# A change to a kernel

A Trainium2 kernel in raw Bass. Each change is traced through the code before it is run; then its result is given, and at the end why.

## The inputs

From the reference program:

~~~python
kernel_name = 'mk_gnn_ffn_d1_gnn_r8_648e0a'
~~~

The reference program's inputs, by name, type and shape:

~~~text
x: float32 [6250, 256]
src: int32 [106250]
dst: int32 [106250]
L0_gnn_Wq: float32 [256, 25]
L0_gnn_bq: float32 [25]
L0_gnn_Wk: float32 [256, 25]
L0_gnn_bk: float32 [25]
L0_ffn_gamma: float32 [256]
L0_ffn_beta: float32 [256]
L0_ffn_Wr: float32 [256, 8]
L0_ffn_br: float32 [8]
L0_ffn_W1: float32 [8, 256, 512]
L0_ffn_b1: float32 [8, 512]
L0_ffn_W2: float32 [8, 512, 256]
L0_ffn_b2: float32 [8, 256]
~~~

## The kernel

This version passes the check below. Parts that the changes do not touch are left out, as marked.

~~~python
import concourse.bass as bass
from concourse import mybir
from contextlib import ExitStack
F32 = mybir.dt.float32
BF16 = mybir.dt.bfloat16
I32 = mybir.dt.int32
I16 = mybir.dt.int16
U32 = mybir.dt.uint32
ALU = mybir.AluOpType
ACT = mybir.ActivationFunctionType
X_AXIS = mybir.AxisListType.X
AT_LEAST = "sem-ge"
P = 128
N = 6250
D = 256
S = 25
E_IN = 106250
NE = 8
H = 512
EPS = 1e-5
NT = -(-N // P)
LAST = N - (NT - 1) * P
CH = 7
NCH = NT // CH
CHROWS = CH * P
NULL_T = NT
NTX = NT + 1
PAD_DST = NT * P - 1
G = 4
GE = G * P
NG = -(-E_IN // GE)
GP = NG // 2
FULLP = E_IN // (2 * GE)
RESTE = E_IN - FULLP * 2 * GE
BAND = P // G
ROW = D + 1 + S
W1COLS = D + 1
XSLOTS = 8
ISLOTS = 8
AHEAD = 8
ICOLS = 80
ITEMS = P * ICOLS
TBITS = 64
BIG = 1e30
DK = 5.0
CAP = 6528
ST = 256
MROW = D + 4
XE_ROWS = NE * CAP
OUT_ROWS = N + ST
def build(nc, x, src, dst, Wq, bq, Wk, bk, gamma, beta, Wr, br, W1, b1, W2, b2, out):
    ctx = ExitStack()
    with ctx:
        def sb(name, shape, dt=F32):
            return ctx.enter_context(nc.sbuf_tensor(name, shape, dt))
        def sem(name):
            return ctx.enter_context(nc.semaphore(name))
        ctx.enter_context(nc.allow_non_contiguous_dma(reason="small columns of weights"))
        rows_dram = nc.dram_tensor("rows_dram", (NT * P, ROW), F32, kind="Internal").ap()
        item_dram = nc.dram_tensor("item_dram", (ITEMS,), I16, kind="Internal").ap()
        xe_dram = nc.dram_tensor("xe_dram", (XE_ROWS, MROW), F32, kind="Internal").ap()
# ... lines 62 to 65 left out
        dstcol = sb("dstcol", [P, NG, G])
        ident = sb("ident", [P, P])
        pen = sb("pen", [P, P], BF16)
# ... lines 69 to 75 left out
        vmask = sb("vmask", [P, 1])
        tail = sb("tail", [P, 2, MROW])
        wqk = sb("wqk", [P, 2, 2 * S])
        bqk = sb("bqk", [P, 2 * S])
        bkcol = sb("bkcol", [S, 1])
        wr = sb("wr", [P, 2, NE])
        brb = sb("brb", [P, NE])
        wrg = sb("wrg", [P, 2, NE])
        lbias = sb("lbias", [P, NE])
        betas = sb("betas", [P, 2, P])
        gcol = sb("gcol", [P, 2])
        bcol = sb("bcol", [P, 2])
        epsc = sb("epsc", [P, 2])
        arena_b = sb("arena_b", [P, 2 * NTX * P])
        kT = arena_b[:, 0:NTX * P]
        iota_n = arena_b[:, NTX * P:2 * NTX * P]
        w1s = arena_b[:, 0:2048].rearrange("p (e c h) -> p e c h", e=2, c=2)
        w2s = arena_b[:, 2048:4096].rearrange("p (e c d) -> p e c d", e=2, c=4)
        b2b = arena_b[:, 4096:6144].rearrange("p (e d) -> p e d", e=NE)
# ... lines 95 to 111 left out
        xlT = sb("xlT", [P, 2, 2, P])
# ... lines 113 to 129 left out
        ilist = sb("ilist", [ICOLS, P], I16)
        incl_i = sb("incl_i", [1, NG + 3], I32)
        idx = sb("idx", [P, ISLOTS, G], I32)
        kts = sb("kts", [S, P])
        qs = sb("qs", [P, G, BAND])
        qT = sb("qT", [BAND, G, P])
        mask = sb("mask", [P, 2, G, P], BF16)
        prob = sb("prob", [P, GE])
        probT = sb("probT", [P, GE])
        mx = sb("mx", [P, 1])
        mnew = sb("mnew", [P, 1])
        nbias = sb("nbias", [P, 2])
        mdiff = sb("mdiff", [P, 2])
        alpha = sb("alpha", [P, 2])
# ... lines 144 to 168 left out
        wtok = sb("wtok", [P, 2])
        tokB = sb("tokB", [P, 2], I32)
        b1e = sb("b1e", [P, 4])
        pb = [ctx.enter_context(nc.psum_tensor(f"pb{i}", [P, 512], F32)) for i in range(8)]
        score_bank = [pb[1], pb[4]]
        sums_bank = [pb[3], pb[5]]
        hidden_bank = [pb[1], pb[2], pb[5], pb[6]]
        s_cst = sem("s_cst"); s_zero = sem("s_zero"); s_wl = sem("s_wl"); s_x = sem("s_x")
        s_xf = [sem(f"s_xf{i}") for i in range(2)]; s_edge = sem("s_edge")
        s_id = sem("s_id"); s_iota = sem("s_iota"); s_grpd = sem("s_grpd"); s_gs = sem("s_gs")
# ... lines 179 to 181 left out
        s_st = sem("s_st"); s_mv = sem("s_mv"); s_ln = sem("s_ln"); s_rs = sem("s_rs"); s_xl = sem("s_xl")
        s_accw = sem("s_accw"); s_tp = sem("s_tp"); s_ev = sem("s_ev"); s_qk = sem("s_qk"); s_kt = sem("s_kt")
        s_qks = sem("s_qks"); s_q = sem("s_q"); s_m0 = sem("s_m0"); s_rw = sem("s_rw"); s_code = sem("s_code")
        s_it = sem("s_it")
        s_idx = [sem(f"s_idx{i}") for i in range(ISLOTS)]
        s_g = [sem(f"s_g{i}") for i in range(XSLOTS)]
        xg_free = sem("xg_free"); xg_ready = sem("xg_ready")
        s_qs = sem("s_qs"); s_qt = sem("s_qt"); s_qTs = sem("s_qTs"); s_kts = sem("s_kts"); s_mask = sem("s_mask")
        s_sc = sem("s_sc"); s_mx = sem("s_mx"); s_mn = sem("s_mn"); s_nb = sem("s_nb"); s_md = sem("s_md")
        s_ms = sem("s_ms"); s_p = sem("s_p"); s_al = sem("s_al"); s_pt = sem("s_pt"); s_pts = sem("s_pts")
        s_pv = sem("s_pv"); s_acc = sem("s_acc")
# ... lines 193 to 207 left out
        def col(ap, i, n=1):
            return ap[:, bass.ds(i, n)]
        item_words = item_row[:, :].bitcast(I32)
        def kept(eng, value, low, high):
            return eng.snap(eng.to_reg(value), donate=True, min_val=low, max_val=high)
        def item_reader(eng, k):
            words, known = {}, {}
            def field(j, shift, bits, high, scale=1):
                w = j // 2
                if w not in words:
                    words[w] = eng.value_load(item_words[0:1, bass.ds(k * 2 + w, 1)], min_val=0, max_val=2 ** 30 - 1)
                if (j, shift, bits) not in known:
                    value = (words[w] >> (16 * (j % 2) + shift)) & bits
                    known[j, shift, bits] = kept(eng, value * scale if scale > 1 else value, 0, high * scale)
                return known[j, shift, bits]
            return (lambda j: field(j, 0, TBITS - 1, NULL_T), lambda j: field(j, 6, 255, NG - 1),
                    lambda j: field(j, 6, XSLOTS - 1, XSLOTS - 1, scale=G))
        def quad_count(eng):
            return eng.value_load(incl_i[0:1, NG:NG + 1], min_val=NG // 4, max_val=NG * NT // 4)
        def last_quad(eng):
            return eng.value_load(incl_i[0:1, NG + 1:NG + 2], min_val=NG // 4 - 1, max_val=NG * NT // 4)
        def counter(eng, k):
            known = {}
            def number(j):
                if j not in known:
                    known[j] = 4 * k + j if isinstance(k, int) else eng.to_reg(k * 4 + j)
                return known[j]
            return number
        def expert_ends(eng, e):
            lo = eng.value_load(eend[0:1, bass.ds(e, 1)], min_val=0, max_val=NE * 25)
            hi = eng.value_load(eend[0:1, bass.ds(e + 1, 1)], min_val=1, max_val=NE * 25)
            return lo, hi
        def x_tiles(ap, lo, n):
            return ap[bass.ds(lo, n * P), :].rearrange("(t p) d -> p t d", p=P)
        @block.sync
        def _(sp):
# ... lines 244 to 269 left out
            def give_back(g, v):
                done = sp.value_load(incl_i[0:1, bass.ds(g, 1)], min_val=1, max_val=NG * NT)
                sp.wait_ge(s_pv, done)
                sp.sem_inc(xg_free, 1)
                sp.dma_start(idx[:, (v + AHEAD) % ISLOTS, :], srccol[:, bass.ds(g + AHEAD, 1), :].rearrange("p o g -> p (o g)"))\
                    .then_inc(s_idx[(v + AHEAD) % ISLOTS], 16)
            def load_x(c, b, last=False):
                if not last:
                    sp.dma_start(xr[:, b, :, :], x_tiles(x, c * CHROWS, CH)).then_inc(a_x[b], 16)
                else:
                    sp.dma_start(xr[:, b, 0:CH - 1, :], x_tiles(x, c * CHROWS, CH - 1)).then_inc(a_x[b], 16)
                    sp.dma_start(xr[0:LAST, b, CH - 1, :], x[(NT - 1) * P:N, :]).then_inc(a_x[b], 16)
# ... lines 282 to 285 left out
                for v in range(ISLOTS):
                    give_back(k * ISLOTS + v, v)
            n_items = kept(sp, quad_count(sp) * 4, NG, ITEMS)
            sp.wait_ge(s_acc, n_items + 1)
            sp.sem_inc(tk_s, 1)
            sp.wait_ge(s_qs, n_items + 3)
            sp.sem_inc(tk_s, 1)
            def store_x2(c, b, k, last=False):
                sp.wait_ge(a_x2, CH * (c + 1))
                if not last:
                    sp.dma_start(x_tiles(out, c * CHROWS, CH), xr[:, b, :, :]).then_inc(a_o[b], 16)
                else:
                    sp.dma_start(x_tiles(out, c * CHROWS, CH - 1), xr[:, b, 0:CH - 1, :]).then_inc(a_o[b], 16)
                    sp.dma_start(out[(NT - 1) * P:N, :], xr[0:LAST, b, CH - 1, :]).then_inc(a_o[b], 16)
# ... lines 300 to 348 left out
        def _(g):
            def cst(ins):
                ins.then_inc(s_cst, 1)
# ... lines 352 to 370 left out
            g.iota(itemidx[:, :], [[P, ICOLS]], base=0, channel_multiplier=1,
                   allow_small_or_imprecise_dtypes=True).then_inc(s_id, 1)
            g.iota(iota8[:, :], [[1, NE]], base=0, channel_multiplier=0,
                   allow_small_or_imprecise_dtypes=True).then_inc(s_id, 1)
            g.iota(ecap[:, :], [[CAP, NE]], base=0, channel_multiplier=0,
                   allow_small_or_imprecise_dtypes=True).then_inc(s_id, 1)
            g.iota(tok[:, :], [[P, NT]], base=0, channel_multiplier=1,
                   allow_small_or_imprecise_dtypes=True).then_inc(s_id, 1)
            g.memset(kT[:, NT * P:NTX * P], 0.0).then_inc(s_id, 1)
            g.memset(acc[:, NULL_T, :], 0.0).then_inc(s_id, 1)
            g.memset(m_all[:, NULL_T:NTX], 0.0).then_inc(s_id, 1)
            g.iota(iota_n, [[1, NTX * P]], base=0, channel_multiplier=0,
                   allow_small_or_imprecise_dtypes=True).then_inc(s_iota, 1)
            g.sem_inc(s_accw, 2)
            def keep(c, b):
                g.wait_ge(s_xl, CH * (c + 1))
                g.sem_inc(tk_g, 1)
                g.tensor_copy(acc[:, bass.ds(c * CH, CH), :], xlr[:, b, :, :]).then_inc(s_accw, 1)
# ... lines 389 to 416 left out
            def load_w(e, b):
                g.dma_start(w1s[:, b, :, :], W1[bass.ds(e, 1), :, :].rearrange("o (c p) h -> p (o c) h", p=P)).then_inc(b_w[b], 16)
                g.dma_start(w2s[:, b, :, :], W2[bass.ds(e, 1), :, :].rearrange("o (c p) d -> p (o c) d", p=P)).then_inc(b_w[b], 16)
            n_items = kept(g, quad_count(g) * 4, NG, ITEMS)
            g.wait_ge(s_acc, n_items + 1)
            g.sem_inc(tk_g, 1)
            load_w(0, 0)
            load_w(1, 1)
            def scatter(c, b, k, last=False):
                g.wait_ge(a_slot, c + 1)
                g.sem_inc(tk_g, 1)
                for u in range(CH):
                    n = LAST if last and u == CH - 1 else P
                    for r in range(2):
                        g.indirect_dma_start(
                            out=xe_dram[:, :], in_=rows[0:n, b, u, :], in_offset=None,
                            out_offset=bass.IndirectOffsetOnAxis(ap=slots[0:n, b, r, u:u + 1], axis=0))\
                            .then_inc(a_sc[b], 16)
# ... lines 435 to 442 left out
            def add_rows(e):
                lo, hi = expert_ends(g, e)
                with g.Fori(lo, hi) as i:
                    for k in range(2):
                        g.wait_ge(b_yb, i * 2 + k + 1)
                        g.sem_inc(tk_g, 1)
                        g.indirect_dma_start(
                            out=out[:, :], in_=ybuf[:, k, :], in_offset=None,
                            out_offset=bass.IndirectOffsetOnAxis(ap=tokB[:, k:k + 1], axis=0),
                            compute_op=ALU.add).then_inc(b_sc, 16)
                        g.wait_ge(b_sc, i * 32 + 16 * (k + 1))
                        g.sem_inc(b_t if k else tk_g, 1)
# ... lines 455 to 461 left out
        def _(v):
# ... lines 463 to 465 left out
            v.memset(qs[:, :, :], 0.0).then_inc(s_v0, 1)
            v.memset(xlr[:, :, :, D:W1COLS], 1.0).then_inc(s_v0, 1)
            v.memset(epsc[:, 0:1], EPS).then_inc(s_v0, 1)
            v.memset(epsc[:, 1:2], EPS * EPS).then_inc(s_v0, 1)
            v.memset(zero8[:, :], 0.0).then_inc(s_v0, 1)
            v.memset(asg[:, :, :], 0.0).then_inc(s_v0, 1)
            v.memset(eend[:, :], 0).then_inc(s_v0, 1)
            v.sem_inc(s_qks, 2)
            v.sem_inc(s_acc, 1)
            v.memset(stepw[:, :], 0.0).then_inc(s_v0, 1)
            v.memset(icode[:, :], 0.0).then_inc(s_v0, 1)
            v.wait_ge(s_edge, 64)
            for k in range(2):
                v.tensor_copy(rawf[0:GP, k, :], raw_i[0:GP, k, :]).then_inc(s_rawf, 1)
            v.wait_ge(s_rawf, 2)
            dg = rawf[0:GP, 1, :].rearrange("p (h n) -> p h n", h=2)
            v.tensor_reduce(gmin[0:GP, :], dg, axis=X_AXIS, op=ALU.min).then_inc(s_eng0, 1)
            v.tensor_reduce(gmax[0:GP, :], dg, axis=X_AXIS, op=ALU.max).then_inc(s_eng0, 1)
            v.wait_ge(s_eng0, 2)
            v.tensor_copy(ghl[0:GP, 0, :], gmax[0:GP, :]).then_inc(s_eng0, 1)
            v.tensor_copy(ghl[0:GP, 1, :], gmin[0:GP, :]).then_inc(s_eng0, 1)
            v.wait_ge(s_eng0, 4)
            v.tensor_scalar(ghl[0:GP, :, :], ghl[0:GP, :, :], 7, None, ALU.arith_shift_right).then_inc(s_eng0, 1)
            v.wait_ge(s_eng0, 5)
            v.tensor_copy(ghf[0:GP, 1, :], ghl[0:GP, 1, :]).then_inc(s_eng0, 1)
            v.tensor_tensor(ghf[0:GP, 0, :], ghl[0:GP, 0, :], ghl[0:GP, 1, :], ALU.subtract).then_inc(s_eng0, 1)
            v.wait_ge(s_eng0, 7)
            v.tensor_scalar(ghf[0:GP, 0, :], ghf[0:GP, 0, :], 1.0, None, ALU.add).then_inc(s_grp, 1)
            v.wait_ge(s_grp, 1)
            v.wait_ge(s_id, 13)
            for k in range(2):
                for h in range(2):
                    v.tensor_scalar(diag[0:GP, 2 * k + h, :], ident[0:GP, 0:GP], ghf[0:GP, k, h:h + 1], None, ALU.mult)\
                        .then_inc(s_grpd, 1)
            v.wait_ge(s_zero, 3)
            def node_tile(t):
                return acc[:, bass.ds(t, 1), 0:D].rearrange("p o d -> p (o d)")
            def statistics_0(c, b):
                for u in range(CH):
                    v.bn_stats(st[:, b, u, :], node_tile(c * CH + u)).then_inc(s_st, 1)
                v.wait_ge(s_st, CH * (c + 1))
                v.sem_inc(tk_v, 1)
                for u in range(CH):
                    v.bn_aggr(mv[:, b, u, :], st[:, b, u, :]).then_inc(s_mv, 1)
            def normalise_0(c, b):
                v.wait_ge(s_tp, CH * (c + 1))
                v.sem_inc(tk_v, 1)
                v.wait_ge(s_accw, c + 1)
                v.sem_inc(tk_v, 1)
                v.wait_ge(s_rs, c + 1)
                v.sem_inc(tk_v, 1)
                for u in range(CH):
                    v.tensor_scalar(xlr[:, b, u, 0:D], node_tile(c * CH + u), mv[:, b, u, 0:1], rstd[:, b, u:u + 1],
                                    ALU.subtract, ALU.mult).then_inc(s_xl, 1)
            def add_biases(c, b):
                made = CH * c + CH if isinstance(c, int) else v.to_reg(c * CH + CH)
                v.tensor_tensor(qk_all[:, bass.ds(c * CH, CH), :],
                                pb[2 + b][:, 0:CH * 2 * S].rearrange("p (u s) -> p u s", u=CH),
                                bqk[:, :].unsqueeze(1).to_broadcast([P, CH, 2 * S]), ALU.add)\
                    .wait_op(s_qk, made, AT_LEAST).then_inc(s_qks, 1)
# ... lines 526 to 532 left out
            for k in range(2):
                v.tensor_copy(cntb[:, k, :].rearrange("p (q h) -> p h q", h=2),
                              pb[3][:, k * 2 * GP:(k + 1) * 2 * GP].rearrange("p (h q) -> p h q", h=2)).then_inc(s_grpd, 1)
            v.wait_ge(s_wl, 16 * 9)
            with v.Fori(0, NCH // 2 - 1) as k:
                for b in range(2):
                    c = 2 * k + b
# ... lines 540 to 593 left out
            v.wait_ge(s_accw, 2 + NCH)
            v.wait_ge(s_kt, 2 + 2 * NCH)
            v.wait_ge(s_ir, 16)
            v.wait_ge(s_iota, 1)
            v.wait_ge(s_id, 13)
            v.tensor_reduce(m_all[:, 0:NT], prod[:, :, :], axis=X_AXIS, op=ALU.add).then_inc(s_m0, 1)
            v.wait_ge(s_m0, 1)
            def edge_mask(i, t, gr):
                v.tensor_tensor(mask[:, i % 2, :, :],
                                iota_n[:, bass.ds(t * P, P)].unsqueeze(1).to_broadcast([P, G, P]),
                                dstcol[:, bass.ds(gr, 1), :].rearrange("p o j -> p (o j)").unsqueeze(2).to_broadcast([P, G, P]),
                                ALU.not_equal).then_inc(s_mask, 1)
            def add_sums(i, t, done):
                a = acc[:, bass.ds(t, 1), :].rearrange("p o d -> p (o d)")
                v.scalar_tensor_tensor(out=a, in0=a, scalar=alpha[:, i % 2:i % 2 + 1], in1=sums_bank[i % 2][:, 0:W1COLS],
                                       op0=ALU.mult, op1=ALU.add).wait_op(s_pv, done, AT_LEAST).then_inc(s_acc, 1)
            def maximum(i, tile, done):
                v.wait_ge(s_sc, done)
                v.tensor_reduce(mx[:, :], score_bank[i % 2][:, :], axis=X_AXIS, op=ALU.max).then_inc(s_mx, 1)
                v.tensor_tensor(mnew[:, :], m_all[:, bass.ds(tile(i), 1)], mx[:, :], ALU.max)\
                    .wait_op(s_mx, done, AT_LEAST).then_inc(s_mn, 1)
                v.wait_ge(s_mn, done)
                v.tensor_scalar(nbias[:, i % 2:i % 2 + 1], mnew[:, :], -1.0 / DK, None, ALU.mult).then_inc(s_nb, 1)
            def keep_maximum(i, t, before, done):
                m = m_all[:, bass.ds(t, 1)]
                ins = v.tensor_tensor(mdiff[:, i % 2:i % 2 + 1], m, mnew[:, :], ALU.subtract)
                if before is not None:
                    ins.wait_op(s_al, before, AT_LEAST)
                ins.then_inc(s_md, 1)
                v.tensor_tensor(m, m, mnew[:, :], ALU.max).wait_op(s_md, done, AT_LEAST).then_inc(s_ms, 1)
            def quad(k):
                cnt = counter(v, k)
                tile, group, _ = item_reader(v, k)
                for i in range(4):
                    first = isinstance(k, int) and i == 0
                    edge_mask(i + 2, tile(i + 2), group(i + 2))
                    maximum(i + 1, tile, cnt(i + 2))
                    if not first:
                        add_sums(i - 1, tile(i - 1), cnt(i))
                    keep_maximum(i + 1, tile(i + 1), None if first else cnt(i), cnt(i + 2))
# ... lines 634 to 642 left out
            n_items = kept(v, n_quads * 4, NG, ITEMS)
            last_tile, all_sums = item_reader(v, last_quad(v))[0](3), v.to_reg(n_items)
            add_sums(3, last_tile, all_sums)
            v.wait_ge(s_acc, n_items + 1)
            v.sem_inc(tk_v, 1)
            def statistics(c, b, loaded):
                t0 = c * CH
                v.reciprocal(rl[:, :], acc[:, bass.ds(t0, CH), D:W1COLS].rearrange("p u o -> p (u o)")).then_inc(a_rl, 1)
                v.wait_ge(a_x[b], loaded)
                v.wait_ge(a_rl, c + 1)
                v.sem_inc(tk_v, 1)
                for u in range(CH):
                    v.scalar_tensor_tensor(out=xr[:, b, u, :], in0=acc[:, bass.ds(t0 + u, 1), 0:D].rearrange("p o d -> p (o d)"),
                                           scalar=rl[:, u:u + 1], in1=xr[:, b, u, :],
                                           op0=ALU.mult, op1=ALU.add).then_inc(a_x2, 1)
                for u in range(CH):
                    v.wait_ge(a_x2, CH * c + u + 1)
                    v.bn_stats(st[:, 0, u, :], xr[:, b, u, :]).then_inc(a_st, 1)
                v.wait_ge(a_st, CH * (c + 1))
                v.sem_inc(tk_v, 1)
                for u in range(CH):
                    v.bn_aggr(mv[:, 0, u, :], st[:, 0, u, :]).then_inc(a_mv, 1)
            def normalise(c, b, scattered):
                v.wait_ge(a_sc[b], scattered * 16 * 2 * CH)
                v.sem_inc(tk_v, 1)
                v.wait_ge(a_rs, c + 1)
                for u in range(CH):
                    v.tensor_scalar(rows[:, b, u, 0:D], xr[:, b, u, :], mv[:, 0, u, 0:1], rstd[:, 0, u:u + 1],
                                    ALU.subtract, ALU.mult).then_inc(a_xn, 1)
            STEPS = 17
            def route(c, b, last=False):
                n = [0]
                def step(ins):
                    ins.then_inc(a_v, 1)
                    n[0] += 1
                def steps():
                    return c * STEPS + n[0]
# ... lines 680 to 725 left out
                v.wait_ge(a_v, steps())
                v.tensor_copy(slots[:, b, :, :], slotf[:, :, :]).then_inc(a_slot, 1)
                assert n[0] == STEPS + last, n[0]
            v.wait_ge(s_id, 13)
            v.tensor_copy(ebase[:, :], ecap[:, :]).then_inc(a_cnt, 1)
            v.wait_ge(a_cnt, 1)
            for h in range(2):
                v.tensor_scalar(wrg[:, h, :], wr[:, h, :], gcol[:, h:h + 1], None, ALU.mult).then_inc(a_wr, 1)
                v.tensor_copy(betas[:, h, :], bcol[:, h:h + 1].to_broadcast([P, P])).then_inc(a_wr, 1)
            statistics(0, 0, 16)
            normalise(0, 0, 0)
# ... lines 737 to 766 left out
            def meta(ready):
                v.wait_ge(b_rl, ready)
                v.tensor_copy(metaA[:, :, :], xrows[:, :, D:MROW]).then_inc(b_meta, 1)
# ... lines 770 to 799 left out
        def _(a):
            a.preload_act_table_set("natural_log_exp_and_others")
            a.sem_inc(s_kt, 2)
            for o, i in ((wqk[:, :, 0:S], Wq.rearrange("(c p) s -> p c s", p=P)),
# ... lines 804 to 808 left out
                         (gcol[:, :], gamma.rearrange("(c p) -> p c", p=P)),
                         (bcol[:, :], beta.rearrange("(c p) -> p c", p=P))):
                a.dma_start(o, i).then_inc(s_wl, 16)
            a.dma_start(bkcol[:, :], bk.rearrange("(s o) -> s o", o=1)).then_inc(s_wl, 16)
            a.wait_ge(s_wl, 16 * 9)
            a.wait_ge(s_v0, 9)
            def inverse_std(c, b):
                a.wait_ge(s_mv, CH * (c + 1))
                nc.scalar.activation(lnv[:, b, :], mv[:, b, :, 1], ACT.Ln, bias=epsc[:, 0:1]).then_inc(s_ln, 1)
                a.wait_ge(s_ln, c + 1)
                nc.scalar.activation(rstd[:, b, :], lnv[:, b, :], ACT.Exp, scale=-0.5).then_inc(s_rs, 1)
            def copy_keys(c, lo, n, bank):
                a.wait_ge(s_qk, CH * c + lo + n)
                a.sem_inc(tk_a, 1)
                nc.scalar.activation(kT[0:S, bass.ds((c * CH + lo) * P, n * P)], bank[0:S, 0:n * P], ACT.Identity,
                                     bias=bkcol[:, :]).then_inc(s_kt, 1)
            def chunk_0(c, b, first=False, last=False):
                for u in range(CH):
                    a.wait_ge(s_tp, 2 * CH + c * CH + u + 1)
                    nc.scalar.copy(xlT[:, (7 * b + u) % 2, :, :].rearrange("p c n -> p (c n)"),
                                   pb[(7 * b + u) % 2][:, 0:D]).then_inc(s_ev, 1)
                    if u == 1 and not first:
                        copy_keys(c - 1, 4, CH - 4, pb[5])
                    if u == 1 and not last:
                        inverse_std(c + 1, 1 - b)
                    if u == CH - 2:
                        copy_keys(c, 0, 4, pb[4])
# ... lines 836 to 850 left out
            a.wait_ge(s_m0, 1)
            a.wait_ge(s_kt, 2 + 2 * NCH)
            def copy_k(t):
                nc.scalar.copy(kts[:, :], kT[0:S, bass.ds(t * P, P)]).then_inc(s_kts, 1)
            def copy_q(ready, slot):
                a.wait_ge(xg_ready, ready)
                a.sem_inc(tk_a, 1)
                nc.scalar.copy(qs[:, :, 0:S], xg[:, bass.ds(slot, G), W1COLS:ROW]).then_inc(s_qs, 1)
            def copy_qT(ahead):
                a.wait_ge(s_qt, ahead)
                for j in range(G):
                    nc.scalar.copy(qT[:, j, :], pb[0][j * BAND:(j + 1) * BAND, 0:P]).then_inc(s_qTs, 1)
            def exponentials(i, done):
                a.wait_ge(s_nb, done)
                nc.scalar.activation(prob[:, :], score_bank[i % 2][:, :], ACT.Exp, bias=nbias[:, i % 2:i % 2 + 1],
                                     scale=1.0 / DK).then_inc(s_p, 1)
            def scale_and_copy(i, done):
                a.wait_ge(s_md, done)
                nc.scalar.activation(alpha[:, i % 2:i % 2 + 1], mdiff[:, i % 2:i % 2 + 1], ACT.Exp, scale=1.0 / DK)\
                    .then_inc(s_al, 1)
                a.wait_ge(s_pt, done)
                nc.scalar.copy(probT[:, :], pb[2][:, :]).then_inc(s_pts, 1)
            def quad(k):
                cnt = counter(a, k)
                tile, group, slot = item_reader(a, k)
                for i in range(4):
                    ready, q_slot = a.to_reg(group(i + 3) + 1), slot(i + 3)
                    exponentials(i, cnt(i + 1))
                    copy_qT(cnt(i + 3))
                    copy_q(ready, q_slot)
                    copy_k(tile(i + 2))
                    scale_and_copy(i, cnt(i + 1))
# ... lines 883 to 891 left out
                quad(k)
            n_items = kept(a, n_quads * 4, NG, ITEMS)
            a.preload_act_table_set("natural_log_exp_and_others")
            a.wait_ge(s_acc, n_items + 1)
            a.sem_inc(tk_a, 1)
            def both_stds(c):
                a.wait_ge(a_mv, CH * (c + 1))
                nc.scalar.activation(lnv[:, 0, :], mv[:, 0, :, 1], ACT.Ln, bias=epsc[:, 1:2], scale=1.0 + EPS).then_inc(a_ln, 1)
                a.wait_ge(a_ln, c + 1)
                nc.scalar.activation(rstd[:, 0, :], lnv[:, 0, :], ACT.Exp, scale=-0.5).then_inc(a_rs, 1)
            def chunk_a(c, b, last=False):
                for u in range(CH):
                    w = (7 * b + u) % 2
                    a.wait_ge(a_tp, c * CH + u + 1)
                    nc.scalar.copy(xnT[:, w, :, :].rearrange("p c n -> p (c n)"), pb[4 + w][:, 0:D]).then_inc(a_ev, 1)
                if not last:
                    both_stds(c + 1)
                a.wait_ge(a_df, c + 1)
                nc.scalar.activation(ex[:, :], tdiff[:, :], ACT.Exp).then_inc(a_ex, 1)
# ... lines 911 to 918 left out
            def xT_copy(ready):
                a.wait_ge(b_xt, ready)
                for h in range(2):
                    nc.scalar.activation(xT[:, h, :], pb[0][:, h * ST:(h + 1) * ST], ACT.Identity,
                                         bias=bcol[:, h:h + 1], scale=gcol[:, h:h + 1]).then_inc(b_xe, 1)
            xT_copy(1)
            with a.Fori(0, NE) as e:
# ... lines 926 to 931 left out
                with a.Fori(lo, hi) as i:
                    rows_ready = [a.to_reg(i * 4 + m + 1) for m in range(4)]
                    ready = a.to_reg(i + 2)
                    for m in range(4):
                        a.wait_ge(b_h, rows_ready[m])
                        nc.scalar.activation(hT[:, m, :], hidden_bank[m][:, 0:ST], ACT.Gelu,
                                             bias=b1e[:, m:m + 1]).then_inc(b_g, 1)
                    xT_copy(ready)
        @block.tensor
        def _(pe):
            mm = nc.tensor.matmul
            pe.wait_ge(s_id, 13)
            pe.wait_ge(s_rawf, 2)
            pe.sem_inc(s_tp, 2 * CH)
            for h in range(2):
# ... lines 947 to 955 left out
                last = mm(pb[3][:, k * GP:(k + 1) * GP], ones[0:GP, :], diag[0:GP, k, :], start=True, stop=True,
                          skip_group_check=True)
            last.then_inc(s_grpb, 1)
            pe.wait_ge(s_wl, 16 * 9)
            def transposes_0(c, b, u):
                pe.wait_ge(s_xl, c * CH + u + 1)
                for h in range(2):
                    last = nc.tensor.transpose(pb[(7 * b + u) % 2][:, h * P:(h + 1) * P], xlr[:, b, u, h * P:(h + 1) * P],
                                               ident[:, :])
                last.then_inc(s_tp, 1)
            def products_0(c, b, u):
                w = (7 * b + u) % 2
                keys = pb[4][0:S, u * P:(u + 1) * P] if u < 4 else pb[5][0:S, (u - 4) * P:(u - 3) * P]
                pe.wait_ge(s_ev, c * CH + u + 1)
                for h in range(2):
                    mm(pb[2 + b][:, u * 2 * S:(u + 1) * 2 * S], xlT[:, w, h, :], wqk[:, h, :], start=h == 0, stop=h == 1,
                       skip_group_check=True)
                for h in range(2):
                    last = mm(keys, wqk[:, h, S:2 * S], xlT[:, w, h, :], start=h == 0, stop=h == 1, skip_group_check=True)
                last.then_inc(s_qk, 1)
            def chunk_0(c, b):
                transposes_0(c, b, 0)
                transposes_0(c, b, 1)
                pe.wait_ge(s_qks, c + 1)
                pe.sem_inc(tk_p, 1)
                pe.wait_ge(s_kt, c * 2 + 1)
                pe.sem_inc(tk_p, 1)
                for u in range(CH):
                    if u == 4:
                        pe.wait_ge(s_kt, c * 2 + 2)
                        pe.sem_inc(tk_p, 1)
                    products_0(c, b, u)
                    if u + 2 < CH:
                        transposes_0(c, b, u + 2)
# ... lines 990 to 993 left out
            pe.wait_ge(s_ec, 4)
            nc.tensor.transpose(pb[6][0:ICOLS, 0:P], icode[:, :], ident[:, :]).then_inc(s_it, 1)
            chunk_0(NCH - 1, 0)
            def q_transposes(ahead):
                pe.wait_ge(s_qs, ahead)
                nc.tensor.transpose(pb[0][:, 0:P], qs[:, :, :].rearrange("p j s -> p (j s)"), ident[:, :]).then_inc(s_qt, 1)
            def scores(i, done):
                pe.wait_ge(s_mask, done)
                for j in range(G):
                    mm(score_bank[i % 2][:, j * P:(j + 1) * P], mask[:, i % 2, j, :], pen[:, :], start=j == 0, stop=False)
                pe.wait_ge(s_kts, done)
                mm(score_bank[i % 2][:, :], kts[:, :], qT[0:S, :, :].rearrange("s j n -> s (j n)"), start=False, stop=True)\
                    .then_inc(s_sc, 1)
            def prob_transposes(done):
                pe.wait_ge(s_p, done)
                for j in range(G):
                    last = nc.tensor.transpose(pb[2][:, j * P:(j + 1) * P], prob[:, j * P:(j + 1) * P], ident[:, :])
                last.then_inc(s_pt, 1)
            def sums(i, slot, done):
                for j in range(G):
                    last = mm(sums_bank[i % 2][:, 0:W1COLS], probT[:, j * P:(j + 1) * P],
                              xg[:, bass.ds(slot + j, 1), 0:W1COLS].rearrange("p o d -> p (o d)"),
                              start=j == 0, stop=j == G - 1)
                    if j == 0:
                        last.wait_op(s_pts, done, AT_LEAST)
                last.then_inc(s_pv, 1)
            def quad(k):
                cnt = counter(pe, k)
                _, _, slot = item_reader(pe, k)
                for i in range(4):
                    first = isinstance(k, int) and i == 0
                    scores(i + 1, cnt(i + 2))
                    if not first:
                        before, made = slot(i - 1), cnt(i)
                    q_transposes(cnt(i + 3))
                    if not first:
                        sums(i - 1, before, made)
                    prob_transposes(cnt(i + 1))
            pe.wait_ge(s_m0, 1)
            n_quads = quad_count(pe)
            q_transposes(1)
# ... lines 1035 to 1038 left out
                quad(k)
            n_items = kept(pe, n_quads * 4, NG, ITEMS)
            last_slot, all_made = item_reader(pe, last_quad(pe))[2](3), pe.to_reg(n_items)
            sums(3, last_slot, all_made)
            pe.wait_ge(s_acc, n_items + 1)
            pe.sem_inc(tk_p, 1)
            pe.wait_ge(a_wr, 4)
            for h in range(2):
                last = mm(pb[3][:, 0:NE], betas[:, h, :], wr[:, h, :], start=h == 0, stop=h == 1)
            last.then_inc(a_lb, 1)
            def transposes_a(c, b, u):
                pe.wait_ge(a_xn, c * CH + u + 1)
                for h in range(2):
                    last = nc.tensor.transpose(pb[4 + (7 * b + u) % 2][:, h * P:(h + 1) * P],
                                               rows[:, b, u, h * P:(h + 1) * P], ident[:, :])
                last.then_inc(a_tp, 1)
            def logits(c, b, u):
                pe.wait_ge(a_ev, c * CH + u + 1)
                for h in range(2):
                    last = mm(pb[6][:, 64 * b + u * NE:64 * b + (u + 1) * NE], xnT[:, (7 * b + u) % 2, h, :], wrg[:, h, :],
                              start=h == 0, stop=h == 1, skip_group_check=True)
                last.then_inc(a_lg, 1)
# ... lines 1061 to 1079 left out
            def x_transposes(loaded, taken=None):
                pe.wait_ge(b_rl, loaded)
                for k in range(2):
                    for h in range(2):
                        if k == 1 and h == 0 and taken is not None:
                            pe.wait_ge(b_ys, taken)
                        last = nc.tensor.transpose(pb[0][:, h * ST + k * P:h * ST + (k + 1) * P],
                                                   xrows[:, k, h * P:(h + 1) * P], ident[:, :])
                last.then_inc(b_xt, 1)
# ... lines 1089 to 1114 left out
_INS = ['x', 'src', 'dst', 'L0_gnn_Wq', 'L0_gnn_bq', 'L0_gnn_Wk', 'L0_gnn_bk', 'L0_ffn_gamma', 'L0_ffn_beta',
        'L0_ffn_Wr', 'L0_ffn_br', 'L0_ffn_W1', 'L0_ffn_b1', 'L0_ffn_W2', 'L0_ffn_b2']
def kernel(**inputs):
# ... lines 1118 to 1123 left out
    for name in _INS:
        a = _np.ascontiguousarray(inputs[name])
        arrays[f"in_{name}_dram"] = a
        args.append(nc.dram_tensor(f"in_{name}_dram", a.shape, _mybir.dt.from_np(a.dtype), kind="ExternalInput").ap())
    args.append(nc.dram_tensor("out_0_dram", (OUT_ROWS, D), _mybir.dt.float32, kind="ExternalOutput").ap())
# ... lines 1129 to 1132 left out
~~~

## The check

Each version is built for the chip and then run in the instruction-level simulator with its race detector on. The run must end, and the outputs must be finite and agree with the reference within bounds. A version can fail by a data race, a semaphore race, a deadlock, NaN or inf, wrong values, a read of memory that it has not written, or a refusal by the build. The simulator fills memory that was never written with NaN and refuses most reads of bytes that still belong to an earlier tile. The race detector takes semaphore waits and drains, with what follows from them, as order. Queue order serves between TensorE's matmuls and transposes, except in the row-tile case below; on another engine it does not order a compute instruction's write after an earlier compute instruction's read, whatever the distance. It also counts as data races, when nothing orders them, two engines on one PSUM bank and 32-partition quadrant, reads included; two matmuls from different row tiles of one tiling mode into one bank and quadrant; and two Pool instructions in which different Q7 cores both read or both write the same 16 partitions, the cores being counted from each operand's start partition. A wait on an engine's compute instruction covers its earlier compute instructions. Most reads of SBUF or PSUM bytes last written under another tensor's name are refused, padding included.

## Change 1, to the kernel above

~~~diff
--- before.py
+++ after.py
@@ -9,6 +9,7 @@
 ALU = mybir.AluOpType
 ACT = mybir.ActivationFunctionType
 X_AXIS = mybir.AxisListType.X
+XY_AXIS = mybir.AxisListType.XY
 AT_LEAST = "sem-ge"
 P = 128
 N = 6250
@@ -76,8 +77,9 @@
         vmask = sb("vmask", [P, 1])
         tail = sb("tail", [P, 2, MROW])
         wqk = sb("wqk", [P, 2, 2 * S])
+        wk4 = sb("wk4", [P, 2, G, BAND])
         bqk = sb("bqk", [P, 2 * S])
-        bkcol = sb("bkcol", [S, 1])
+        bkcol = sb("bkcol", [P, 1])
         wr = sb("wr", [P, 2, NE])
         brb = sb("brb", [P, NE])
         wrg = sb("wrg", [P, 2, NE])
@@ -86,9 +88,10 @@
         gcol = sb("gcol", [P, 2])
         bcol = sb("bcol", [P, 2])
         epsc = sb("epsc", [P, 2])
-        arena_b = sb("arena_b", [P, 2 * NTX * P])
+        arena_b = sb("arena_b", [P, 9816])
         kT = arena_b[:, 0:NTX * P]
-        iota_n = arena_b[:, NTX * P:2 * NTX * P]
+        iota_p = sb("iota_p", [P, P])
+        first_node = sb("first_node", [P, NTX])
         w1s = arena_b[:, 0:2048].rearrange("p (e c h) -> p e c h", e=2, c=2)
         w2s = arena_b[:, 2048:4096].rearrange("p (e c d) -> p e c d", e=2, c=4)
         b2b = arena_b[:, 4096:6144].rearrange("p (e d) -> p e d", e=NE)
@@ -130,12 +133,12 @@
         ilist = sb("ilist", [ICOLS, P], I16)
         incl_i = sb("incl_i", [1, NG + 3], I32)
         idx = sb("idx", [P, ISLOTS, G], I32)
-        kts = sb("kts", [S, P])
+        kts = sb("kts", [P, P])
         qs = sb("qs", [P, G, BAND])
-        qT = sb("qT", [BAND, G, P])
+        qT = sb("qT", [P, P])
         mask = sb("mask", [P, 2, G, P], BF16)
         prob = sb("prob", [P, GE])
-        probT = sb("probT", [P, GE])
+        probT = sb("probT", [P, 2, GE])
         mx = sb("mx", [P, 1])
         mnew = sb("mnew", [P, 1])
         nbias = sb("nbias", [P, 2])
@@ -169,9 +172,10 @@
         wtok = sb("wtok", [P, 2])
         tokB = sb("tokB", [P, 2], I32)
         b1e = sb("b1e", [P, 4])
-        pb = [ctx.enter_context(nc.psum_tensor(f"pb{i}", [P, 512], F32)) for i in range(8)]
-        score_bank = [pb[1], pb[4]]
-        sums_bank = [pb[3], pb[5]]
+        ps = ctx.enter_context(nc.psum_tensor("pb", [P, 8 * 512], F32))
+        pb = [ps[:, i * 512:(i + 1) * 512] for i in range(8)]
+        score_banks = ps[:, 4 * 512:8 * 512].rearrange("p (j n) -> p j n", j=G)[:, :, 0:P]
+        sums_bank = [pb[3], pb[1]]
         hidden_bank = [pb[1], pb[2], pb[5], pb[6]]
         s_cst = sem("s_cst"); s_zero = sem("s_zero"); s_wl = sem("s_wl"); s_x = sem("s_x")
         s_xf = [sem(f"s_xf{i}") for i in range(2)]; s_edge = sem("s_edge")
@@ -182,7 +186,7 @@
         s_st = sem("s_st"); s_mv = sem("s_mv"); s_ln = sem("s_ln"); s_rs = sem("s_rs"); s_xl = sem("s_xl")
         s_accw = sem("s_accw"); s_tp = sem("s_tp"); s_ev = sem("s_ev"); s_qk = sem("s_qk"); s_kt = sem("s_kt")
         s_qks = sem("s_qks"); s_q = sem("s_q"); s_m0 = sem("s_m0"); s_rw = sem("s_rw"); s_code = sem("s_code")
-        s_it = sem("s_it")
+        s_it = sem("s_it"); s_wz = sem("s_wz")
         s_idx = [sem(f"s_idx{i}") for i in range(ISLOTS)]
         s_g = [sem(f"s_g{i}") for i in range(XSLOTS)]
         xg_free = sem("xg_free"); xg_ready = sem("xg_ready")
@@ -286,7 +290,7 @@
                 for v in range(ISLOTS):
                     give_back(k * ISLOTS + v, v)
             n_items = kept(sp, quad_count(sp) * 4, NG, ITEMS)
-            sp.wait_ge(s_acc, n_items + 1)
+            sp.wait_ge(s_acc, n_items + 2)
             sp.sem_inc(tk_s, 1)
             sp.wait_ge(s_qs, n_items + 3)
             sp.sem_inc(tk_s, 1)
@@ -376,10 +380,11 @@
                    allow_small_or_imprecise_dtypes=True).then_inc(s_id, 1)
             g.iota(tok[:, :], [[P, NT]], base=0, channel_multiplier=1,
                    allow_small_or_imprecise_dtypes=True).then_inc(s_id, 1)
-            g.memset(kT[:, NT * P:NTX * P], 0.0).then_inc(s_id, 1)
             g.memset(acc[:, NULL_T, :], 0.0).then_inc(s_id, 1)
             g.memset(m_all[:, NULL_T:NTX], 0.0).then_inc(s_id, 1)
-            g.iota(iota_n, [[1, NTX * P]], base=0, channel_multiplier=0,
+            g.iota(iota_p[:, :], [[1, P]], base=0, channel_multiplier=0,
+                   allow_small_or_imprecise_dtypes=True).then_inc(s_iota, 1)
+            g.iota(first_node[:, :], [[P, NTX]], base=0, channel_multiplier=0,
                    allow_small_or_imprecise_dtypes=True).then_inc(s_iota, 1)
             g.sem_inc(s_accw, 2)
             def keep(c, b):
@@ -418,7 +423,7 @@
                 g.dma_start(w1s[:, b, :, :], W1[bass.ds(e, 1), :, :].rearrange("o (c p) h -> p (o c) h", p=P)).then_inc(b_w[b], 16)
                 g.dma_start(w2s[:, b, :, :], W2[bass.ds(e, 1), :, :].rearrange("o (c p) d -> p (o c) d", p=P)).then_inc(b_w[b], 16)
             n_items = kept(g, quad_count(g) * 4, NG, ITEMS)
-            g.wait_ge(s_acc, n_items + 1)
+            g.wait_ge(s_acc, n_items + 2)
             g.sem_inc(tk_g, 1)
             load_w(0, 0)
             load_w(1, 1)
@@ -471,9 +476,12 @@
             v.memset(asg[:, :, :], 0.0).then_inc(s_v0, 1)
             v.memset(eend[:, :], 0).then_inc(s_v0, 1)
             v.sem_inc(s_qks, 2)
-            v.sem_inc(s_acc, 1)
+            v.sem_inc(s_acc, 2)
             v.memset(stepw[:, :], 0.0).then_inc(s_v0, 1)
             v.memset(icode[:, :], 0.0).then_inc(s_v0, 1)
+            v.memset(wk4[:, :, :, :], 0.0).then_inc(s_wz, 1)
+            v.memset(bkcol[:, :], 0.0).then_inc(s_wz, 1)
+            v.memset(kT[:, NT * P:NTX * P], 0.0).then_inc(s_wz, 1)
             v.wait_ge(s_edge, 64)
             for k in range(2):
                 v.tensor_copy(rawf[0:GP, k, :], raw_i[0:GP, k, :]).then_inc(s_rawf, 1)
@@ -492,7 +500,7 @@
             v.wait_ge(s_eng0, 7)
             v.tensor_scalar(ghf[0:GP, 0, :], ghf[0:GP, 0, :], 1.0, None, ALU.add).then_inc(s_grp, 1)
             v.wait_ge(s_grp, 1)
-            v.wait_ge(s_id, 13)
+            v.wait_ge(s_id, 12)
             for k in range(2):
                 for h in range(2):
                     v.tensor_scalar(diag[0:GP, 2 * k + h, :], ident[0:GP, 0:GP], ghf[0:GP, k, h:h + 1], None, ALU.mult)\
@@ -533,7 +541,7 @@
             for k in range(2):
                 v.tensor_copy(cntb[:, k, :].rearrange("p (q h) -> p h q", h=2),
                               pb[3][:, k * 2 * GP:(k + 1) * 2 * GP].rearrange("p (h q) -> p h q", h=2)).then_inc(s_grpd, 1)
-            v.wait_ge(s_wl, 16 * 9)
+            v.wait_ge(s_wl, 16 * 16)
             with v.Fori(0, NCH // 2 - 1) as k:
                 for b in range(2):
                     c = 2 * k + b
@@ -594,22 +602,23 @@
             v.wait_ge(s_accw, 2 + NCH)
             v.wait_ge(s_kt, 2 + 2 * NCH)
             v.wait_ge(s_ir, 16)
-            v.wait_ge(s_iota, 1)
-            v.wait_ge(s_id, 13)
+            v.wait_ge(s_iota, 2)
+            v.wait_ge(s_id, 12)
             v.tensor_reduce(m_all[:, 0:NT], prod[:, :, :], axis=X_AXIS, op=ALU.add).then_inc(s_m0, 1)
             v.wait_ge(s_m0, 1)
             def edge_mask(i, t, gr):
-                v.tensor_tensor(mask[:, i % 2, :, :],
-                                iota_n[:, bass.ds(t * P, P)].unsqueeze(1).to_broadcast([P, G, P]),
-                                dstcol[:, bass.ds(gr, 1), :].rearrange("p o j -> p (o j)").unsqueeze(2).to_broadcast([P, G, P]),
-                                ALU.not_equal).then_inc(s_mask, 1)
+                v.scalar_tensor_tensor(
+                    out=mask[:, i % 2, :, :], in0=iota_p[:, :].unsqueeze(1).to_broadcast([P, G, P]),
+                    scalar=first_node[:, bass.ds(t, 1)],
+                    in1=dstcol[:, bass.ds(gr, 1), :].rearrange("p o j -> p (o j)").unsqueeze(2).to_broadcast([P, G, P]),
+                    op0=ALU.add, op1=ALU.not_equal).then_inc(s_mask, 1)
             def add_sums(i, t, done):
                 a = acc[:, bass.ds(t, 1), :].rearrange("p o d -> p (o d)")
                 v.scalar_tensor_tensor(out=a, in0=a, scalar=alpha[:, i % 2:i % 2 + 1], in1=sums_bank[i % 2][:, 0:W1COLS],
                                        op0=ALU.mult, op1=ALU.add).wait_op(s_pv, done, AT_LEAST).then_inc(s_acc, 1)
             def maximum(i, tile, done):
                 v.wait_ge(s_sc, done)
-                v.tensor_reduce(mx[:, :], score_bank[i % 2][:, :], axis=X_AXIS, op=ALU.max).then_inc(s_mx, 1)
+                v.tensor_reduce(mx[:, :], score_banks[:, :, :], axis=XY_AXIS, op=ALU.max).then_inc(s_mx, 1)
                 v.tensor_tensor(mnew[:, :], m_all[:, bass.ds(tile(i), 1)], mx[:, :], ALU.max)\
                     .wait_op(s_mx, done, AT_LEAST).then_inc(s_mn, 1)
                 v.wait_ge(s_mn, done)
@@ -643,7 +652,7 @@
             n_items = kept(v, n_quads * 4, NG, ITEMS)
             last_tile, all_sums = item_reader(v, last_quad(v))[0](3), v.to_reg(n_items)
             add_sums(3, last_tile, all_sums)
-            v.wait_ge(s_acc, n_items + 1)
+            v.wait_ge(s_acc, n_items + 2)
             v.sem_inc(tk_v, 1)
             def statistics(c, b, loaded):
                 t0 = c * CH
@@ -726,7 +735,7 @@
                 v.wait_ge(a_v, steps())
                 v.tensor_copy(slots[:, b, :, :], slotf[:, :, :]).then_inc(a_slot, 1)
                 assert n[0] == STEPS + last, n[0]
-            v.wait_ge(s_id, 13)
+            v.wait_ge(s_id, 12)
             v.tensor_copy(ebase[:, :], ecap[:, :]).then_inc(a_cnt, 1)
             v.wait_ge(a_cnt, 1)
             for h in range(2):
@@ -809,8 +818,11 @@
                          (gcol[:, :], gamma.rearrange("(c p) -> p c", p=P)),
                          (bcol[:, :], beta.rearrange("(c p) -> p c", p=P))):
                 a.dma_start(o, i).then_inc(s_wl, 16)
-            a.dma_start(bkcol[:, :], bk.rearrange("(s o) -> s o", o=1)).then_inc(s_wl, 16)
-            a.wait_ge(s_wl, 16 * 9)
+            a.wait_ge(s_wz, 3)
+            for j in range(G):
+                a.dma_start(wk4[:, :, j, 0:S], Wk.rearrange("(c p) s -> p c s", p=P)).then_inc(s_wl, 16)
+                a.dma_start(bkcol[j * BAND:j * BAND + S, :], bk.rearrange("(s o) -> s o", o=1)).then_inc(s_wl, 16)
+            a.wait_ge(s_wl, 16 * 16)
             a.wait_ge(s_v0, 9)
             def inverse_std(c, b):
                 a.wait_ge(s_mv, CH * (c + 1))
@@ -820,7 +832,7 @@
             def copy_keys(c, lo, n, bank):
                 a.wait_ge(s_qk, CH * c + lo + n)
                 a.sem_inc(tk_a, 1)
-                nc.scalar.activation(kT[0:S, bass.ds((c * CH + lo) * P, n * P)], bank[0:S, 0:n * P], ACT.Identity,
+                nc.scalar.activation(kT[:, bass.ds((c * CH + lo) * P, n * P)], bank[:, 0:n * P], ACT.Identity,
                                      bias=bkcol[:, :]).then_inc(s_kt, 1)
             def chunk_0(c, b, first=False, last=False):
                 for u in range(CH):
@@ -851,25 +863,25 @@
             a.wait_ge(s_m0, 1)
             a.wait_ge(s_kt, 2 + 2 * NCH)
             def copy_k(t):
-                nc.scalar.copy(kts[:, :], kT[0:S, bass.ds(t * P, P)]).then_inc(s_kts, 1)
+                nc.scalar.copy(kts[:, :], kT[:, bass.ds(t * P, P)]).then_inc(s_kts, 1)
             def copy_q(ready, slot):
                 a.wait_ge(xg_ready, ready)
                 a.sem_inc(tk_a, 1)
                 nc.scalar.copy(qs[:, :, 0:S], xg[:, bass.ds(slot, G), W1COLS:ROW]).then_inc(s_qs, 1)
             def copy_qT(ahead):
                 a.wait_ge(s_qt, ahead)
-                for j in range(G):
-                    nc.scalar.copy(qT[:, j, :], pb[0][j * BAND:(j + 1) * BAND, 0:P]).then_inc(s_qTs, 1)
+                nc.scalar.copy(qT[:, :], pb[0][:, 0:P]).then_inc(s_qTs, 1)
             def exponentials(i, done):
                 a.wait_ge(s_nb, done)
-                nc.scalar.activation(prob[:, :], score_bank[i % 2][:, :], ACT.Exp, bias=nbias[:, i % 2:i % 2 + 1],
+                nc.scalar.activation(prob[:, :].rearrange("p (j n) -> p j n", j=G),
+                                     score_banks[:, :, :], ACT.Exp, bias=nbias[:, i % 2:i % 2 + 1],
                                      scale=1.0 / DK).then_inc(s_p, 1)
             def scale_and_copy(i, done):
+                a.wait_ge(s_pt, done)
+                nc.scalar.copy(probT[:, i % 2, :], pb[2][:, :]).then_inc(s_pts, 1)
                 a.wait_ge(s_md, done)
                 nc.scalar.activation(alpha[:, i % 2:i % 2 + 1], mdiff[:, i % 2:i % 2 + 1], ACT.Exp, scale=1.0 / DK)\
                     .then_inc(s_al, 1)
-                a.wait_ge(s_pt, done)
-                nc.scalar.copy(probT[:, :], pb[2][:, :]).then_inc(s_pts, 1)
             def quad(k):
                 cnt = counter(a, k)
                 tile, group, slot = item_reader(a, k)
@@ -892,7 +904,7 @@
                 quad(k)
             n_items = kept(a, n_quads * 4, NG, ITEMS)
             a.preload_act_table_set("natural_log_exp_and_others")
-            a.wait_ge(s_acc, n_items + 1)
+            a.wait_ge(s_acc, n_items + 2)
             a.sem_inc(tk_a, 1)
             def both_stds(c):
                 a.wait_ge(a_mv, CH * (c + 1))
@@ -940,7 +952,7 @@
         @block.tensor
         def _(pe):
             mm = nc.tensor.matmul
-            pe.wait_ge(s_id, 13)
+            pe.wait_ge(s_id, 12)
             pe.wait_ge(s_rawf, 2)
             pe.sem_inc(s_tp, 2 * CH)
             for h in range(2):
@@ -956,7 +968,7 @@
                 last = mm(pb[3][:, k * GP:(k + 1) * GP], ones[0:GP, :], diag[0:GP, k, :], start=True, stop=True,
                           skip_group_check=True)
             last.then_inc(s_grpb, 1)
-            pe.wait_ge(s_wl, 16 * 9)
+            pe.wait_ge(s_wl, 16 * 16)
             def transposes_0(c, b, u):
                 pe.wait_ge(s_xl, c * CH + u + 1)
                 for h in range(2):
@@ -965,13 +977,14 @@
                 last.then_inc(s_tp, 1)
             def products_0(c, b, u):
                 w = (7 * b + u) % 2
-                keys = pb[4][0:S, u * P:(u + 1) * P] if u < 4 else pb[5][0:S, (u - 4) * P:(u - 3) * P]
+                keys = pb[4][:, u * P:(u + 1) * P] if u < 4 else pb[5][:, (u - 4) * P:(u - 3) * P]
                 pe.wait_ge(s_ev, c * CH + u + 1)
                 for h in range(2):
                     mm(pb[2 + b][:, u * 2 * S:(u + 1) * 2 * S], xlT[:, w, h, :], wqk[:, h, :], start=h == 0, stop=h == 1,
                        skip_group_check=True)
                 for h in range(2):
-                    last = mm(keys, wqk[:, h, S:2 * S], xlT[:, w, h, :], start=h == 0, stop=h == 1, skip_group_check=True)
+                    last = mm(keys, wk4[:, h, :, :].rearrange("p j s -> p (j s)"), xlT[:, w, h, :], start=h == 0, stop=h == 1,
+                              skip_group_check=True)
                 last.then_inc(s_qk, 1)
             def chunk_0(c, b):
                 transposes_0(c, b, 0)
@@ -997,21 +1010,28 @@
             def q_transposes(ahead):
                 pe.wait_ge(s_qs, ahead)
                 nc.tensor.transpose(pb[0][:, 0:P], qs[:, :, :].rearrange("p j s -> p (j s)"), ident[:, :]).then_inc(s_qt, 1)
-            def scores(i, done):
+            def scores(i, done, taken=None):
                 pe.wait_ge(s_mask, done)
+                if taken is not None:
+                    pe.wait_ge(s_p, taken)
                 for j in range(G):
-                    mm(score_bank[i % 2][:, j * P:(j + 1) * P], mask[:, i % 2, j, :], pen[:, :], start=j == 0, stop=False)
+                    mm(score_banks[:, j, :], mask[:, i % 2, j, :], pen[:, :], start=True, stop=False)
                 pe.wait_ge(s_kts, done)
-                mm(score_bank[i % 2][:, :], kts[:, :], qT[0:S, :, :].rearrange("s j n -> s (j n)"), start=False, stop=True)\
-                    .then_inc(s_sc, 1)
+                pe.wait_ge(s_qTs, done)
+                for j in range(G):
+                    band = slice(j * BAND, j * BAND + S)
+                    last = mm(score_banks[:, j, :], kts[band, :], qT[band, :], start=False, stop=True)
+                last.then_inc(s_sc, 1)
             def prob_transposes(done):
                 pe.wait_ge(s_p, done)
                 for j in range(G):
                     last = nc.tensor.transpose(pb[2][:, j * P:(j + 1) * P], prob[:, j * P:(j + 1) * P], ident[:, :])
                 last.then_inc(s_pt, 1)
-            def sums(i, slot, done):
+            def sums(i, slot, done, added):
+                if added is not None:
+                    pe.wait_ge(s_acc, added)
                 for j in range(G):
-                    last = mm(sums_bank[i % 2][:, 0:W1COLS], probT[:, j * P:(j + 1) * P],
+                    last = mm(sums_bank[i % 2][:, 0:W1COLS], probT[:, i % 2, j * P:(j + 1) * P],
                               xg[:, bass.ds(slot + j, 1), 0:W1COLS].rearrange("p o d -> p (o d)"),
                               start=j == 0, stop=j == G - 1)
                     if j == 0:
@@ -1022,13 +1042,13 @@
                 _, _, slot = item_reader(pe, k)
                 for i in range(4):
                     first = isinstance(k, int) and i == 0
-                    scores(i + 1, cnt(i + 2))
+                    scores(i + 1, cnt(i + 2), cnt(i + 1))
                     if not first:
                         before, made = slot(i - 1), cnt(i)
                     q_transposes(cnt(i + 3))
+                    prob_transposes(cnt(i + 1))
                     if not first:
-                        sums(i - 1, before, made)
-                    prob_transposes(cnt(i + 1))
+                        sums(i - 1, before, made, None if first or (isinstance(k, int) and i < 2) else cnt(i))
             pe.wait_ge(s_m0, 1)
             n_quads = quad_count(pe)
             q_transposes(1)
@@ -1039,8 +1059,8 @@
                 quad(k)
             n_items = kept(pe, n_quads * 4, NG, ITEMS)
             last_slot, all_made = item_reader(pe, last_quad(pe))[2](3), pe.to_reg(n_items)
-            sums(3, last_slot, all_made)
-            pe.wait_ge(s_acc, n_items + 1)
+            sums(3, last_slot, all_made, pe.to_reg(n_items))
+            pe.wait_ge(s_acc, n_items + 2)
             pe.sem_inc(tk_p, 1)
             pe.wait_ge(a_wr, 4)
             for h in range(2):
~~~

### Trace

**Step 1. The diff, hunk by hunk.**
- `XY_AXIS` is a new constant.
- `wk4` [P,2,4,32] is new; `bkcol` grows to [P,1].
- `arena_b` shrinks to 9816 columns; `iota_n` gives way to `iota_p` and `first_node`.
- `kts` and `qT` become [P,P]; `probT` becomes [P,2,GE].
- PSUM becomes one tensor `ps`, with `pb[i]` as slices; `score_banks` is banks 4 to 7, 128 columns each; `sums_bank` is banks 3 and 1.
- `s_wz` is new. `s_acc` starts at 2, and its final waits become `n_items + 2`.
- `s_id` goes from 13 to 12, `s_iota` from 1 to 2, `s_wl` from 9 to 16 transfers.
- Vector clears `wk4`, `bkcol` and the null block of `kT`.
- `edge_mask` becomes a `scalar_tensor_tensor`; `maximum` reduces over XY.
- Scalar copies keys on 128 partitions, `copy_qT` is one copy, and `scale_and_copy` swaps its halves.
- PE: `products_0` uses `wk4`; `scores` uses four banks and four row bands; `prob_transposes` precedes `sums`; `sums` waits on `s_acc`.

**Step 2. Setup counts.** Are the bytes of `wk4` and `bkcol` written before use? Three memsets raise `s_wz`; `a.wait_ge(s_wz, 3)` stands before the loop of eight transfers. Before, 16*9 counted eight listed transfers plus `bkcol`; now 8 + 8 = 16, which matches `16 * 16` on v, a and pe. One Pool memset left `s_id`, giving 12, and two iotas give `s_iota` 2. Padding rows 25 to 31 of each band hold zero weights and zero bias, so `kT` is finite on all 128 partitions. Counts close.

**Step 3. Arena.** `kT` needs 50*128 = 6400 columns and `b2b` ends at 6144, both below 9816. The slices in the omitted lines 95 to 111 are not visible, so no more is claimed about them.

**Step 4. Operand legality.** `edge_mask` adds the [P,1] scalar `first_node[:, t]` to `iota_p` and compares with `dstcol`; the values are small integers, exact in fp32. All inputs start in the same quadrant. `score_banks[:, :, :]` steps 512 elements in a later dimension, staying in each partition; the Trainium skill's advanced page says one instruction may read several PSUM banks. The bands start at partitions 0, 32, 64 and 96 with K = 25, which are row-tile positions. Each band writes its own bank 4 + j, so no two of the bands' row tiles meet in a bank. The mask matmul with `start=True` opens each bank and the band matmul closes it. Legal.

**Step 5. Single-buffered score banks.** Can `scores(i+1)` overwrite scores still being read? Item 5 waits `s_p` ≥ 5, the fifth exponential (item 4). That exponential waited `s_nb` ≥ 5, after the vector maximum of item 4. Both readers are done. `pe.wait_ge(s_m0, 1)` covers earlier readers of banks 1 and 3 to 5, since Vector waited `s_kt` and Scalar's `xlT` copies precede it.

**Step 6. qT, kts, prob and pb[2].** In trip i, `copy_qT(cnt(i+3))` waits for a transpose queued after `scores(i+1)`, so old `qT` and `kts` have been read. `scores` now waits `s_qTs`, with one increment per item, and the numbers agree. `prob` for item i is written after the wait `s_pt` ≥ i in the preceding trip. `pb[2]` is rewritten after `s_p` ≥ i+1, which covers Scalar's earlier copy of item i-1.

**Step 7. probT and the sums banks.** `probT[i % 2]` is written after `s_pt` ≥ i+1; PE queued `sums(i-2)` before that transpose, so the slot was read. `sums(i-1)` waits `s_acc` ≥ i; with start 2 this means i-2 additions, through item i-3, the prior user of the bank. The last `sums` waits n, which likewise means item n-3. Closes.

**Step 8. Deadlock.** In trip i PE needs `s_p` i+1, `s_mask` i+2 and `s_kts` i+2, all from earlier trips or from the preceding exponential. Scalar's `s_pt` i+1 comes from PE before `sums(i-1)`, and `s_md` i+1 comes from Vector trip i-1. Nothing waits on itself.

**Step 9. alpha in the steady state.** Formerly `alpha` was written before `probT`, so `s_pts` then `s_pv` covered it. Now `nc.scalar.copy(probT...)` raises `s_pts` first and the activation writing `alpha` comes after. Does `add_sums(i-1)` still see its `alpha`?
- Trip i calls `maximum(i + 1, tile, cnt(i + 2))` before it, waiting `s_sc` ≥ i+2.
- PE's `scores(i+1)` had waited `s_p` ≥ i+1, which is `exponentials(i)`.
- Scalar queued `exponentials(i)` after `scale_and_copy(i-1)`, and a wait on an engine's compute instruction covers its earlier compute instructions.

For item 5, in trip 6: `s_sc` ≥ 8, then `s_p` ≥ 7, then exponential 6, then `alpha` of item 5. In `quad(0)`, trip 1 reaches item 0 by `s_p` ≥ 2. Ordered inside the loop, by the new `taken` wait alone.

**Step 10. alpha for the last item.** After the loop Vector runs `add_sums(3, last_tile, all_sums)`, reading `alpha[:, 1]` for item n-1. No further `maximum` precedes it. What has Vector waited for?
- The last trip's `maximum` waits `s_sc` ≥ n+1. `scores(n)` waited `s_p` ≥ n, the exponential of item n-1, which Scalar issues before `scale_and_copy` of that item. Its `alpha` is not covered.
- The last `keep_maximum` has `before = cnt(3)` = n-1, so `s_al` ≥ n-1 covers item n-2 only.
- `add_sums` waits `s_pv` ≥ n. The final `sums` waited `s_pts` ≥ n, raised by the `probT` copy, and `s_acc` ≥ n. The `alpha` activation follows that copy on Scalar, so neither covers it.

Between the loop and this call the printed lines hold only `kept`, `value_load` and `to_reg`. Omitted lines 634 to 642 stand before `n_items`; no wait on `s_al` there is assumed. The write of `alpha[:, 1]` by Scalar and its read by Vector are therefore unordered.

**Step 11. Does timing matter?** The `alpha` activation is one column and probably lands while PE runs its four matmuls, so the value would likely be right. The race detector counts waits, not durations. A null last item still reads `alpha`.

**Step 12. Weighing.** Counts, banks, PSUM reuse and progress close. The one open access is the final `alpha` read, present on every schedule because the swapped order removed the coverage that `s_pts` gave. The forecast is a data race in SBUF on `alpha`, between Scalar's last exponential and Vector's last `add_sums`.

Verdict before the run: it fails with a data race (chance of passing: 12 in 100).

### Result

The version failed with a data race.

~~~text
RaceCondition: Single-core race (core 0)
READ(alpha) without proper synchronization with prior op WRITE(alpha) which is Activation instruction #1641, but this READ is only synchronized with Activation instructions through #1640.
Prior Instruction I-3875 : ACT Activation wait:S[s_md]>=R[Activation_tmp_3749] out=[dt.float32@alpha_set+1:[[2, 128], [1, 1]]] in=[dt.float32@mdiff_set+1:[[2, 128], [1, 1]], 0, 0.2, 0] func=ActivationFunctionType.Exp  update:S[s_al]++1
Current Instruction I-2319 : DVE TensorScalarPtr wait:S[s_pv]>=R[DVE_tmp_2281] out=[dt.float32@acc_set:R[DVE_tmp_2317][[12850, 128], [1, 257]]] in=[dt.float32@acc_set:R[DVE_tmp_2317][[12850, 128], [1, 257]], dt.float32@alpha_set+1:[[2, 128], [1, 1]], dt.float32@pb_set+512:[[4096, 128], [1, 257]]] op0=AluOpType.mult reverse0=False op1=AluOpType.add reverse1=False apply_transpose=False is_tensor_scalar_addr=False is_scalar_tensor_tensor=True is_tensor_tensor_scan=False negate_second_output=False  update:S[s_acc]++1
~~~

## Trying a fix

Step 10 found this: I-2319 is `add_sums(3, ...)`, reading `alpha` column 1 and `pb` at 512, bank 1; Activation #1641 writes that column, and the read is ordered only through #1640. A repair needs Vector to wait `s_al` at `n_items`; inside the loop `taken` already serves.

~~~diff
--- before.py
+++ after.py
@@ -652,4 +652,5 @@
             n_items = kept(v, n_quads * 4, NG, ITEMS)
             last_tile, all_sums = item_reader(v, last_quad(v))[0](3), v.to_reg(n_items)
+            v.wait_ge(s_al, all_sums)
             add_sums(3, last_tile, all_sums)
             v.wait_ge(s_acc, n_items + 2)
~~~

Scalar raises `s_al` once per item, as `keep_maximum` with `before = cnt(i)` already assumes, so a wait for n covers the last `alpha` write. That activation needs only `s_md` of an earlier trip and the `probT` copy, so no cycle arises. The risk is a second fault in the later phases, which this run did not reach: the smaller arena and the merged PSUM tensor. The printed accesses there look ordered, so passing is likely. Chance of passing: 85 in 100.

The patched version passed the check.

The run confirms that the wait on `s_al` closes the race and that no second fault stood behind it in the simulator; the patched version was not run on a chip. The patch cures the fault and adds no more order than the read needs: one wait, outside the loop. It keeps the whole change, the swapped order in `scale_and_copy` included. It is not the only repair: with the `alpha` activation back in front of the `probT` copy, `s_pts` would cover the read again. That `s_al` reaches `n_items` rests in part on Scalar's left-out lines 883 to 891, just before its last printed `quad(k)`; the patched run ended without the race, which bears the count out. No other printed reader of `alpha` needs mending.

## Why change 1 failed

The deciding rule is the check's: a wait on an engine's compute instruction covers its earlier compute instructions, not later ones. In the original kernel the Exp stood before the `probT` copy, so `s_pts`, then `sums`, then `s_pv` ordered it before the same `add_sums` line.

A chip would be exposed too: the Trainium skill's overview says engines run in parallel and unsynchronised access to the same memory is a real hazard.

The trace in hindsight. The forecast was right, by the real cause; step 10 decided it.

Step 9 is false in "by the new `taken` wait alone". `prob_transposes(cnt(i+1))` now precedes `sums(i-1)` on PE and also waits `s_p` at i+1, so the `s_pv` of `add_sums(i-1)` covers `exponentials(i)`, and with it that `alpha`, a second way. This does not help the last item, whose `sums` has no transpose of a later item's `prob` before it.

Step 10 assumed no wait on `s_al` in left-out lines at the end of the loop; the message bears out that none covers the read.

To carry over. When two instructions on one engine are swapped, list every access that relied on the later one's semaphore to cover the earlier one, and check the accesses after the loop, where no next trip supplies another wait.
